# A change to a kernel

A Trainium2 kernel in raw Bass. Each change is traced through the code before it is run; then its result is given, and at the end why.

## The inputs

The reference program's inputs, by name, type and shape:

~~~text
x: float32 [8, 128, 128]
ctx_1024: float32 [8, 128, 128]
L0_attn_in_proj_w: float32 [512, 128]
L0_attn_conv_w: float32 [256, 1, 4]
L0_attn_conv_bias: float32 [256]
L0_attn_x_proj_w: float32 [40, 256]
L0_attn_dt_proj_w: float32 [256, 8]
L0_attn_dt_proj_bias: float32 [256]
L0_attn_A_log: float32 [256, 16]
L0_attn_D_skip: float32 [256]
L0_attn_convb_w: float32 [256, 1, 4]
L0_attn_convb_bias: float32 [256]
L0_attn_x_proj_b_w: float32 [40, 256]
L0_attn_dt_proj_b_w: float32 [256, 8]
L0_attn_dt_proj_b_bias: float32 [256]
L0_attn_A_b_log: float32 [256, 16]
L0_attn_D_b_skip: float32 [256]
L0_attn_out_proj_w: float32 [128, 256]
L0_xattn_Wq: float32 [128, 128]
L0_xattn_Wk: float32 [128, 128]
L0_xattn_Wv: float32 [128, 128]
L0_xattn_Wo: float32 [128, 128]
L0_ffn_gate_w: float32 [128, 8]
L0_ffn_w1: float32 [8, 128, 512]
L0_ffn_w2: float32 [8, 512, 128]
~~~

## The kernel

This version passes the check below. Parts that the changes do not touch are left out, as marked.

~~~python
from contextlib import ExitStack
import concourse.bass as bass
from concourse import mybir
F32 = mybir.dt.float32
BF16 = mybir.dt.bfloat16
U32 = mybir.dt.uint32
ALU = mybir.AluOpType
ACT = mybir.ActivationFunctionType
AX = mybir.AxisListType
P = 128
BANK = 512
EPS = 1e-5
def decoder_layer_kernel(nc, x, ctx_1024, in_proj_w, conv_w, conv_bias, x_proj_w, dt_proj_w, dt_proj_bias,
                         A_log, D_skip, convb_w, convb_bias, x_proj_b_w, dt_proj_b_w, dt_proj_b_bias,
                         A_b_log, D_b_skip, out_proj_w, Wq, Wk, Wv, Wo, gate_w, w1, w2, out):
    B, S, D = x.shape
    T = B * S
    TH = T // 2
    HB = B // 2
    DI = in_proj_w.shape[0] // 2
    NH = DI // P
    N = A_log.shape[1]
    R = dt_proj_w.shape[1]
    K = conv_w.shape[2]
    PAD = K - 1
    SP = S + 2 * PAD
    B3, C0, DT0 = 3 * N, 64, 96
    XM = DT0 + R
    VB = 6
    HEADS = 16
    DH = D // HEADS
    GH = 4
    CH = 8
    LAST = 2 * B + 6
    ROUTE0 = 2 * B + 3
    E = gate_w.shape[1]
    F = w1.shape[2]
    FC = F // P
    CAP = 160
    HC = CAP // 2
    SLOTS = E * CAP
    ST = SLOTS // P
    SCALE = float(DH) ** -0.5
    assert S == P and D == P and TH == BANK and NH == 2 and CH * S == 2 * BANK
    d_slots = nc.dram_tensor("dispatched_tokens", (SLOTS + T, D), F32).ap()
    d_expert = nc.dram_tensor("expert_outputs", (SLOTS + P, D), F32).ap()
    with ExitStack() as ctx:
        def sb(name, shape, dt=F32):
            return ctx.enter_context(nc.sbuf_tensor(name, shape, dt))
        def sem(name):
            return ctx.enter_context(nc.semaphore(name))
        bank = ctx.enter_context(nc.psum_tensor("bank", [P, 8, BANK], F32))
        ident = sb("ident", [P, P])
        x_tok = sb("x_tok", [P, B, D])
        ctx_tok = sb("ctx_tok", [P, B, D])
# ... lines 56 to 72 left out
        winT = sb("winT", [P, 2 * NH, P])
        woutT = sb("woutT", [P, NH, D])
        xprojT = sb("xprojT", [P, 2, NH, XM])
        dtT = sb("dtT", [P, 2, NH, P])
        qkvT = sb("qkvT", [P, 3, D])
        woT = sb("woT", [P, HEADS // GH, D])
        diag_d = sb("diag_d", [P, 2, NH, P])
        sel = sb("sel", [B3, N, P], BF16)
        uT = sb("uT", [P, 2, NH, T])
        szT = sb("szT", [P, NH, T])
        sel_id = sb("sel_id", [B3, N])
        parts = sb("parts", [B3, 2, T], BF16)
        rows = sb("rows", [P, T])
        c_col = sb("c_col", [P, 2, B, N])
        acc = sb("acc", [P, VB, DI])
        y_part = wkT[:, :, :, :].rearrange("p a k d -> p a (k d)")
        soft_t = sb("soft_t", [P, T])
        delta = sb("delta", [P, 2, NH, T])
        du = uT
        arena = sb("arena", [P, 12, T])
        head_mask = sb("head_mask", [P, GH])
        k_maskT = sb("k_maskT", [P, B, GH, S])
        k_flat = k_maskT[:, :, :, :].rearrange("p b j k -> p (b j k)")
        v_pad = delta[:, :, :, :].rearrange("p a h t -> p (a h t)").rearrange("p (b h e) -> p b h e", b=B, h=HEADS)
        x1 = x_tok
        x2 = ctx_tok
        stats = sb("stats", [P, B, 6])
        moments = sb("moments", [P, B, 2])
        rstd = sb("rstd", [P, B])
        neg_half = sb("neg_half", [P, B])
        soft_buf = k_flat.rearrange("p (c t) -> p c t", t=T)
        soft = [[(soft_buf[:, 2 * h, :], soft_buf[:, 2 * h + 1, :], arena[:, 8 + h, :]) for h in range(NH)],
                [(soft_buf[:, 2 * h, :], soft_buf[:, 2 * h + 1, :], soft_buf[:, 2 * h, :]) for h in range(NH)]]
        soft_rest = [[soft_t[:, :], arena[:, 10, :]], [soft_t[:, :], soft_t[:, :]]]
        rmax = sb("rmax", [P, 2, CH])
        rsum = sb("rsum", [P, 2, CH])
        route = sb("route", [P, 3, B, E])
        route_b = sb("route_b", [P, 8, B])
        zeros = sb("zeros", [P, D])
        tri = sb("tri", [P, P], BF16)
        ones = sb("ones", [P, P], BF16)
        route_mask_bf = sb("route_mask_bf", [P, B, E], BF16)
        rev_e = sb("rev_e", [P, B, E])
        dump = sb("dump", [P, B])
        slot_u = sb("slot_u", [P, B], U32)
        take_u = sb("take_u", [P, B], U32)
        wk = arena[:, 8, :].rearrange("p (a k d) -> p a k d", a=2, k=K)
        u_pre = delta[:, 1, :, :]
        xi = k_flat[:, 0:B * SP].rearrange("p (b s) -> p b s", b=B)
        ctxT = arena[:, 10, :]
        dA = [[arena[:, 2 * (g % 2) + h, :] for h in range(NH)] for g in range(2)]
        dBx = [[arena[:, 4 + 2 * (g % 2) + h, :] for h in range(NH)] for g in range(2)]
        hs = [[arena[:, 8 + 2 * (g % 2) + h, :] for h in range(NH)] for g in range(2)]
        wo_pad = arena[:, 11, 0:BANK].rearrange("p (h e) -> p h e", h=HEADS)
        rests = soft_t[0:2 * N, :]
        y_rest = arena[:, 0, 0:BANK]
        yzT = uT[:, 0, :, :]
        res1 = arena[:, 8, :].rearrange("p (b d) -> p b d", b=B)
        x1T = arena[:, 9, :]
        qT = arena[:, 10, :]
        prob = [arena[:, c, :].rearrange("p (h k) -> p h k", h=CH) for c in range(3)]
        probT = [arena[:, 3 + c, :].rearrange("p (h k) -> p h k", h=CH) for c in range(2)]
        outT = [arena[:, 6, BANK * c:BANK * c + BANK] for c in range(2)]
        res2 = arena[:, 8, :].rearrange("p (b d) -> p b d", b=B)
        x2T = arena[:, 9, :]
        xe = arena[:, 0:2, :].rearrange("p a t -> p (a t)")[:, 0:SLOTS].rearrange("p (j d) -> p j d", j=ST)
        xeT = arena[:, 2:4, :].rearrange("p a t -> p (a t)")[:, 0:SLOTS]
        eoT = [arena[:, 9, CAP * k:CAP * k + CAP] for k in range(2)]
        hid = [arena[:, 4 + e, 0:FC * CAP].rearrange("p (c s) -> p c s", c=FC) for e in range(2)]
        eo = arena[:, 6:8, :].rearrange("p a (e s d) -> p (a e) s d", s=2, d=D)
        back = arena[:, 10, :].rearrange("p (b d) -> p b d", b=B)
        res3 = arena[:, 8, :].rearrange("p (b d) -> p b d", b=B)
        y_out = arena[:, 11, :].rearrange("p (b d) -> p b d", b=B)
        mamba_in = [(conv_w, conv_bias, x_proj_w, dt_proj_w, dt_proj_bias, A_log, D_skip),
                    (convb_w, convb_bias, x_proj_b_w, dt_proj_b_w, dt_proj_b_bias, A_b_log, D_b_skip)]
        def col(vec, h):
            return vec_cols[:, NH * vec + h:NH * vec + h + 1]
        x_in, win_in, small_in, wout_in = sem("x_in"), sem("win_in"), sem("small_in"), sem("wout_in")
        conv_w_in, small_gp_in = sem("conv_w_in"), sem("small_gp_in")
        ctx_in, attn_w_in, moe_w_in = sem("ctx_in"), sem("attn_w_in"), sem("moe_w_in")
        full = [sem(f"bank{i}_full") for i in range(8)]
        read = [sem(f"bank{i}_read") for i in range(8)]
        dve, act, pool = sem("dve_steps"), sem("act_steps"), sem("pool_steps")
        ident_ok, consts_ok, dtw_ok, pads_ok = sem("ident_ok"), sem("consts_ok"), sem("dtw_ok"), sem("pads_ok")
        wk_ok, diag_ok, sel_ok, head_mask_ok = sem("wk_ok"), sem("diag_ok"), sem("sel_ok"), sem("head_mask_ok")
        dt_rows_ok, parts_ok, a_exp, a_ok = sem("dt_rows_ok"), sem("parts_ok"), sem("a_exp"), sem("a_ok")
        rest_added, sel_id_ok = sem("rest_added"), sem("sel_id_ok")
        xpad_ok, conv_ok, silu_ok, e_used = sem("xproj_pad_ok"), sem("conv_ok"), sem("silu_ok"), sem("e_used")
        soft_in, delta_ok, du_ok = sem("softplus_terms"), sem("delta_ok"), sem("du_ok")
        b_bc, b_sb = sem("b_broadcast"), sem("b_in_sbuf")
        u_used = sem("u_used")
        dA_ok, dBx_ok, scanned = sem("dA_ok"), sem("dBx_ok"), sem("scanned")
        turned, acc_ok, part_ok, added = sem("turned"), sem("acc_ok"), sem("y_part_ok"), sem("added")
        var_ok, rstd_ok, x1_ok, x2_ok = sem("var_ok"), sem("rstd_ok"), sem("x1_ok"), sem("x2_ok")
        exp_ok, sums_ok, prob_ok = sem("exp_ok"), sem("sums_ok"), sem("prob_ok")
        av_half = sem("av_half")
        wo_pad_ok, v_zero = sem("wo_pad_ok"), sem("v_zero")
        gate_d, gate_exp, route_mask = sem("gate_shifted"), sem("gate_exp"), sem("route_mask")
        slots_ok, zero_ok, dispatched = sem("slots_ok"), sem("zero_ok"), sem("dispatched")
        xe_in = [sem(f"xe_in{k}") for k in range(2)]
        take_ok, eo_out, y_ok, stored = sem("take_ok"), sem("eo_out"), sem("y_ok"), sem("stored")
        gathered = [sem(f"gathered_pair{k}") for k in range(B // 2)]
        plan = [("xT0", 0), ("xT1", 1), ("winT", 2), ("wkT0", 3)]
        plan += [("xi0", 0), ("xi1", 1), ("xproj", 6), ("u0_0", 4), ("u0_1", 5), ("dtw", 7), ("wkT1", 0), ("woutT", 1)]
        plan += [("x0_0", 2), ("x0_1", 3), ("qkv", 6), ("z00", 0), ("z01", 1), ("z10", 7), ("z11", 4), ("woT", 5)]
        plan += [("c0", 4)]
        plan += [(f"d0{h}{th}", 2 * h + th) for h in range(NH) for th in range(2)]
        plan += [("skip0_0", 7), ("skip0_1", 4), ("skip0_2", 5), ("y_rest", 6), ("u1_0", 2), ("u1_1", 3)]
        scan_from = len(plan)
        plan += [("x1_0", 7), ("x1_1", 7)]
        plan += [(f"d1{h}{th}", 7) for h in range(NH) for th in range(2)]
        plan += [("c1", 7), ("skip1_0", 7), ("skip1_1", 7), ("skip1_2", 7)]
        plan += [(f"yT{h}{th}", 2 * th + h) for th in range(2) for h in range(NH)]
        plan += [("ctxT0", 6), ("ctxT1", 7)]
        plan += [("o0", 4), ("o1", 5), ("k0", 0), ("v0", 1), ("k1", 2), ("v1", 3)]
        plan += [("x1T0", 6), ("q0", 4), ("x1T1", 7), ("s0", 0, 2), ("q1", 5), ("s1", 2, 2)]
        for i in range(LAST):
            if 1 <= i < 2 * B - 1:
# ... lines 191 to 201 left out
        for e in range(E + 2):
            plan += [(f"h{e}", 2 * (e % 2), 2)] if e < E else []
            plan += [(f"eoT{e - 1}", 4 + (e - 1) % 2)] if 1 <= e <= E else []
            plan += [(f"eo{e - 2}", 6 + e % 2)] if e >= 2 else []
        where, before, holder, uses = {}, {}, [None] * 8, [0] * 8
        for n, (name, i, *width) in enumerate(plan):
            if n == scan_from:
                held_at_scan, holder = holder[0:6], [None] * 6 + holder[6:8]
            banks = range(i, i + (width or [1])[0])
            where[name] = (i, uses[i])
            before[name] = sorted({holder[k] for k in banks} - {None})
            uses[i] += 1
            for k in banks:
                holder[k] = name
        def wait_read(eng, name):
            i, n = where[name]
            eng.wait_ge(read[i], n + 1)
        def to_fill(pe, name):
            for old in before[name]:
                wait_read(pe, old)
            return bank[:, where[name][0], :]
        def filled(name, last):
            last.then_inc(full[where[name][0]], 1)
        def to_read(eng, name):
            i, n = where[name]
            eng.wait_ge(full[i], n + 1)
            return bank[:, i, :]
        def was_read(name, last):
            last.then_inc(read[where[name][0]], 1)
        ROWS_AT, C_AT, D_AT, SKIP_AT = (0, 2), 8, (4, 5, 6, 7), (9, 10, 11)
        EXP_AT, REST_AT, ADD_AT, LN_AT, DELTA_AT, DU_AT = (7, 9), (8, 10), (9, 11), 11, (12, 13), (13, 14)
        def half(th):
            return slice(TH * th, TH * th + TH)
        def group(g):
            return slice(HB * g, HB * g + HB)
        def tiles(ap, n):
            return ap.rearrange("p (a c) -> p a c", a=n)
        def split_rests(eng, link, dr, th):
            cols = half(th)
            link(eng.tensor_copy(parts[0:2 * N, dr, cols], rests[:, cols]))
            link(eng.tensor_tensor(rests[0:N, cols], rests[0:N, cols], parts[0:N, dr, cols], ALU.subtract))
            eng.tensor_copy(parts[0:N, dr, cols], rests[0:N, cols]).then_inc(parts_ok, 1)
# ... lines 244 to 283 left out
        def _(gp):
            steps = [0]
            def link(ins):
                steps[0] += 1
                ins.then_inc(pool, 1)
                gp.wait_ge(pool, steps[0])
# ... lines 290 to 304 left out
            gp.wait_ge(attn_w_in, 64)
            gp.tensor_copy(wo_pad[:, :, 0:DH], wqkvo[:, 3, :].rearrange("p (h e) -> p h e", h=HEADS)).then_inc(wo_pad_ok, 1)
            gp.memset(zeros[:, :], 0.0).then_inc(consts_ok, 1)
            gp.memset(neg_half[:, :], -0.5).then_inc(consts_ok, 1)
# ... lines 309 to 312 left out
            gp.iota(rev_e[:, :, :], pattern=[[0, B], [-1, E]], base=E, channel_multiplier=0,
                    allow_small_or_imprecise_dtypes=True).then_inc(consts_ok, 1)
            gp.iota(dump[:, :], pattern=[[S, B]], base=SLOTS, channel_multiplier=1,
                    allow_small_or_imprecise_dtypes=True).then_inc(consts_ok, 1)
            wait_read(gp, "xproj")
            for dr in range(2):
# ... lines 319 to 326 left out
            def add_rest(dr, h):
                gp.wait_ge(e_used, NH * dr + h + 1)
                relu = soft[dr][h][1]
                if dr == 0:
                    for th in range(2):
                        wait_read(gp, f"d0{h}{th}")
                gp.tensor_tensor(relu, relu, soft_rest[dr][h], ALU.add).then_inc(rest_added, 1)
            add_rest(0, 0)
            def dbx_step(g, slot, dr, restarts=False):
                gp.wait_ge(b_sb, g + 1)
                for h in range(NH):
                    if isinstance(g, int) and g == 0:
                        gp.wait_ge(du_ok, h + 1)
                    if not isinstance(g, int) or g >= 2:
                        gp.wait_ge(scanned, NH * (g - 2) + h + 1)
                    if restarts:
                        edge = (S - 1) * dr
                        link(gp.memset(tiles(dA[slot][h], B)[:, :, edge:edge + 1], 0.0))
                    gp.tensor_tensor(dBx[slot][h], du[:, dr, h, :], b_row[:, slot, :], ALU.mult).then_inc(dBx_ok, 1)
            for g in range(N):
                dbx_step(g, g % 2, 0, restarts=g < 2)
# ... lines 348 to 350 left out
                if g in DELTA_AT:
# ... lines 352 to 354 left out
                    gp.wait_ge(rest_added, 1 + h + 1)
                    gp.tensor_tensor(delta[:, 1, h, :], relu, ln, ALU.add).then_inc(delta_ok, 1)
            gp.wait_ge(du_ok, 2 * NH)
            for j in range(2):
# ... lines 359 to 362 left out
            def rstd_of(norm, g):
                gp.wait_ge(var_ok, B * norm + HB * g + HB)
                link(gp.tensor_scalar(rstd[:, group(g)], moments[:, group(g), 1], EPS, None, ALU.add))
                gp.tensor_tensor(rstd[:, group(g)], rstd[:, group(g)], neg_half[:, group(g)],
                                 ALU.pow).then_inc(rstd_ok, 1)
            def rstds(norm):
                for g in range(2):
                    rstd_of(norm, g)
            gp.wait_ge(dA_ok, NH * 2 * N)
            gp.memset(v_pad[:, :, :, DH:32], 0.0).then_inc(v_zero, 1)
            rstds(0)
            for i in range(2 * B):
                gp.wait_ge(sums_ok, i + 1)
                gp.tensor_tensor(prob[i % 3], prob[i % 3], rsum[:, i % 2, :].unsqueeze(2).to_broadcast([P, CH, S]),
                                 ALU.mult).then_inc(prob_ok, 1)
            rstds(1)
            gp.wait_ge(zero_ok, 32)
            for g in range(2):
                gp.wait_ge(slots_ok, g + 1)
                for b in range(HB * g, HB * g + HB):
                    gp.indirect_dma_start(d_slots, bass.IndirectOffsetOnAxis(slot_u[:, b:b + 1], 0),
                                          x2[:, b, :], None).then_inc(dispatched, 16)
            gp.wait_ge(take_ok, 2)
            gp.wait_ge(eo_out, 16 * (E // 2))
# ... lines 387 to 391 left out
        def _(sc):
            def evacuate(name, dst, rearranged=lambda ap: ap, func=ACT.Copy, **how):
                was_read(name, sc.activation(dst, rearranged(to_read(sc, name)), func, **how))
            evacuate("xT1", xT[:, group(1), PAD:PAD + S], lambda ap: tiles(ap, HB))
# ... lines 396 to 399 left out
            def silu_u(dr):
                for th in range(2):
                    evacuate(f"u{dr}_{th}", uT[:, dr, 0, half(th)], func=ACT.Silu, bias=col(dr, 0))
                sc.wait_ge(conv_ok, dr + 1)
                sc.activation(uT[:, dr, 1, :], u_pre[:, dr, :], ACT.Silu, bias=col(dr, 1)).then_inc(silu_ok, 1)
            wait_read(sc, "xproj")
            silu_u(0)
            evacuate("dtw", dtT[DT0:XM, :, :, :].rearrange("p a h e -> p (a h) e"),
                     lambda ap: tiles(ap, 2 * NH)[DT0:XM, :, :])
            def copy_rows(dr, th):
                sc.activation(rows[C0:XM, half(th)], to_read(sc, f"x{dr}_{th}")[C0:XM, :],
                              ACT.Copy).then_inc(dt_rows_ok, 1)
            def copy_c(dr):
                evacuate(f"c{dr}", c_col[:, dr, :, :], lambda ap: tiles(ap[:, 0:B * N], B))
            def absolute(dr, h, th):
                sc.activation(soft[dr][h][0][:, half(th)], to_read(sc, f"d{dr}{h}{th}"), ACT.Abs,
                              bias=col(2 + dr, h)).then_inc(act, 1)
            def exp_abs(dr, h):
                e = soft[dr][h][0]
                sc.wait_ge(act, 2 * NH * dr + 2 * h + 2)
                sc.activation(e, e, ACT.Exp, scale=-1.0).then_inc(soft_in, 1)
            def log_one_plus(dr, h):
                e, _, ln = soft[dr][h]
                sc.wait_ge(soft_in, 2 * NH * dr + NH)
                if dr:
                    sc.wait_ge(e_used, NH * dr + h + 1)
                sc.activation(ln, e, ACT.Ln, bias=1.0).then_inc(soft_in, 1)
# ... lines 427 to 444 left out
            def y_parts(g, n, slot, dr):
                sc.wait_ge(turned, 4 * g + 4)
                if not isinstance(g, int) or g >= 2:
                    sc.wait_ge(added, g - 1)
                for b in range(VB, B):
                    at = DI * (b - VB)
                    last = sc.activation(y_part[:, slot, at:at + DI], bank[:, 5, at:at + DI], ACT.Copy,
                                         scale=c_col[:, dr, b, bass.ds(n, 1)])
                last.then_inc(part_ok, 1)
            def scan_step(g, n, slot, dr):
                sc.wait_ge(b_bc, g + 1)
                if not isinstance(g, int) or g >= 2:
                    sc.wait_ge(dBx_ok, NH * (g - 1))
                sc.activation(b_row[:, slot, :], bank[:, 0:2, :].rearrange("p a t -> p (a t)"),
                              ACT.Copy).then_inc(b_sb, 1)
                inner = slice(1 - dr, S - dr)
                for h in range(NH):
                    if isinstance(g, int) and g == 0:
# ... lines 463 to 465 left out
                    sc.activation(tiles(dA[slot][h], B)[:, :, inner], tiles(delta[:, dr, h, :], B)[:, :, inner],
                                  ACT.Exp, scale=a_neg[:, dr, h, bass.ds(n, 1)]).then_inc(dA_ok, 1)
            sc.wait_ge(a_ok, 1)
            wait_read(sc, "c0")
            for pair in range(VB // 2):
                evacuate(f"skip0_{pair}", acc[:, 2 * pair:2 * pair + 2, :], lambda ap: tiles(ap, 2))
            for g in range(N):
# ... lines 473 to 481 left out
                if g - 2 in D_AT:
                    h, th = D_AT.index(g - 2) // 2, D_AT.index(g - 2) % 2
                    absolute(1, h, th)
                    evacuate(f"d1{h}{th}", soft[1][h][1][:, half(th)], func=ACT.Relu, bias=col(3, h))
                if g in EXP_AT:
                    exp_abs(1, EXP_AT.index(g))
                if g == LN_AT:
                    for h in range(NH):
                        log_one_plus(1, h)
            sc.wait_ge(delta_ok, 2 * NH)
            for j in range(2):
                scan_step(N + j, j, j, 1)
                y_parts(N + j - 2, N + j - 2, j, 0)
            with sc.Fori(1, N // 2, 1) as i:
                for j in range(2):
                    scan_step(N + 2 * i + j, 2 * i + j, j, 1)
                    y_parts(N + 2 * i + j - 2, 2 * i + j - 2, j, 1)
            for j in range(2):
                y_parts(2 * N - 2 + j, N - 2 + j, j, 1)
            evacuate("y_rest", y_rest)
            for g in range(2):
                evacuate(f"ctxT{g}", ctxT[:, half(g)])
            for g in range(2):
                sc.wait_ge(head_mask_ok, 1)
                src = tiles(to_read(sc, f"k{g}"), HB)
                for j in range(GH):
                    last = sc.activation(k_maskT[:, group(g), j, :], src, ACT.Copy, scale=head_mask[:, j:j + 1])
                was_read(f"k{g}", last)
                evacuate(f"v{g}", v_pad[:, group(g), :, 0:DH].rearrange("p b h e -> p (b h) e"),
                         lambda ap: tiles(ap, HB * HEADS))
            evacuate("x1T1", x1T[:, half(1)])
            evacuate("q1", qT[:, half(1)])
            def route_exp(g):
                sc.wait_ge(gate_d, g + 1)
                sc.activation(route[:, 1, group(g), :], route[:, 0, group(g), :], ACT.Exp).then_inc(gate_exp, 1)
            for i in range(LAST):
                if i < 2 * B:
                    wait_read(sc, f"s{i}")
                    sc.activation(prob[i % 3], prob[i % 3], ACT.Exp, scale=SCALE).then_inc(exp_ok, 1)
                if 2 <= i < 2 * B + 2:
                    c = i - 2
                    to_read(sc, f"pT{c}")
                    if c >= 2:
                        if c % 2:
                            to_read(sc, f"av{c // 2 - 1}")
                        else:
                            sc.wait_ge(av_half, c // 2)
                    was_read(f"pT{c}", sc.activation(probT[c % 2].rearrange("p h k -> p (h k)"),
                                                     bank[:, 4:6, :].rearrange("p a t -> p (a t)"), ACT.Copy))
                if i % 2 == 0 and 4 <= i < 2 * B + 4:
                    b = i // 2 - 2
                    if b >= 2:
                        to_read(sc, f"wo{b - 2}")
                    evacuate(f"av{b}", outT[b % 2])
                if i == ROUTE0 + 1:
                    route_exp(0)
            evacuate("x2T1", x2T[:, half(1)])
            route_exp(1)
            evacuate("xeT0", xeT[:, 0:BANK])
            evacuate("xeT2", xeT[:, 2 * BANK:SLOTS], lambda ap: ap[:, 0:SLOTS - 2 * BANK])
            for e in range(E):
                to_read(sc, f"h{e}")
                if e >= 2:
                    to_read(sc, f"eoT{e - 2}")
                i = where[f"h{e}"][0]
                was_read(f"h{e}", sc.activation(
                    hid[e % 2], bank[:, i:i + 2, :].rearrange("p a (c s) -> p (a c) s", c=2)[:, :, 0:CAP], ACT.Relu))
        @block.tensor
        def _(pe):
            def turn(dst, src):
                return pe.transpose(dst, src, ident[0:src.shape[0], 0:src.shape[0]])
            def turn_group(name, sources):
                dst = to_fill(pe, name)
                for n, src in enumerate(sources):
                    last = turn(dst[0:src.shape[1], src.shape[0] * n:src.shape[0] * (n + 1)], src)
                filled(name, last)
            pe.wait_ge(ident_ok, 1)
# ... lines 559 to 569 left out
            def project_in(name, c, th):
                dst = to_fill(pe, name)
                filled(name, pe.matmul(dst, winT[:, c, :], xT[:, group(th), PAD:PAD + S], start=True, stop=True))
            for th in range(2):
                project_in(f"xi{th}", 1, th)
            def conv(dr):
                wait_read(pe, f"wkT{dr}")
                for th in range(2):
                    dst = to_fill(pe, f"u{dr}_{th}")
                    for k in range(K):
                        off = k if dr == 0 else 2 * PAD - k
                        last = pe.matmul(dst, wkT[:, dr, k, :], xT[:, group(th), off:off + S],
                                         start=(k == 0), stop=(k == K - 1))
                    filled(f"u{dr}_{th}", last)
            pe.wait_ge(small_in, 16 * 8)
            dst = to_fill(pe, "xproj")
            RX = R + 2 * N
# ... lines 587 to 597 left out
            def project_rows(dr, th):
                wait_read(pe, f"u{dr}_{th}")
                pe.wait_ge(silu_ok, dr + 1)
                dst = to_fill(pe, f"x{dr}_{th}")
                for h in range(NH):
                    last = pe.matmul(dst[0:XM, :], xprojT[:, dr, h, :], uT[:, dr, h, half(th)],
                                     start=(h == 0), stop=(h == NH - 1))
                filled(f"x{dr}_{th}", last)
            def turn_c(dr):
                pe.wait_ge(dt_rows_ok, 2 * dr + 2)
                dst = to_fill(pe, f"c{dr}")
                for b in range(B):
                    last = pe.transpose(dst[:, N * b:N * b + N], rows[C0:C0 + N, S * b:S * b + S],
                                        ident[C0:C0 + N, C0:C0 + N])
                filled(f"c{dr}", last)
            def project_delta(dr, h, th):
                pe.wait_ge(dt_rows_ok, 2 * dr + th + 1)
                dst = to_fill(pe, f"d{dr}{h}{th}")
                filled(f"d{dr}{h}{th}", pe.matmul(dst, dtT[DT0:XM, dr, h, :], rows[DT0:XM, half(th)],
                                                  start=True, stop=True))
# ... lines 618 to 649 left out
            def to_all(dr, n, done):
                for th in range(2):
                    last = pe.matmul(bank[:, th, :], sel[:, bass.ds(n, 1), :].rearrange("p a m -> p (a m)"),
                                     parts[:, dr, half(th)], start=True, stop=True)
                last.then_inc(done, 1)
            def add_part(g, slot):
                pe.wait_ge(part_ok, g + 1)
                return pe.matmul(bank[:, 6, :], ident[:, :], y_part[:, slot, :], start=False, stop=False,
                                 skip_group_check=True)
# ... lines 659 to 708 left out
            for j in range(2):
                scan_step(2 * N - 2 + j, j, None)
            add_part(2 * N - 2, 0)
            filled("y_rest", add_part(2 * N - 1, 1))
# ... lines 713 to 715 left out
            for th in range(2):
                if th:
                    wait_read(pe, "y_rest")
                for h in range(NH):
                    sources = [acc[:, b, P * h:P * h + P] if b < VB else
                               y_rest[:, DI * (b - VB) + P * h:DI * (b - VB) + P * h + P]
                               for b in range(HB * th, HB * th + HB)]
# ... lines 723 to 737 left out
            def turn_x1(g):
                pe.wait_ge(x1_ok, HB * (g + 1))
                turn_group(f"x1T{g}", [x1[:, b, :] for b in range(HB * g, HB * g + HB)])
            def queries(g):
                wait_read(pe, f"x1T{g}")
                dst = to_fill(pe, f"q{g}")
                filled(f"q{g}", pe.matmul(dst, qkvT[:, 0, :], x1T[:, half(g)], start=True, stop=True))
            for g in range(2):
                wait_read(pe, f"ctxT{g}")
                dst = to_fill(pe, f"k{g}")
                filled(f"k{g}", pe.matmul(dst, qkvT[:, 1, :], ctxT[:, half(g)], start=True, stop=True))
                dst = to_fill(pe, f"v{g}")
                for b in range(HB):
                    t0 = TH * g + S * b
                    last = pe.matmul(dst[:, D * b:D * b + D], ctxT[:, t0:t0 + S], qkvT[:, 2, :],
                                     start=True, stop=True)
                filled(f"v{g}", last)
            def scores(i):
                b, c = i // 2, i % 2
                to_fill(pe, f"s{i}")
                wait_read(pe, f"k{b // HB}")
                wait_read(pe, f"q{b // HB}")
                for g in (2 * c, 2 * c + 1):
                    rows = slice(32 * g, 32 * g + 32)
                    last = pe.matmul(bank[:, g, :], qT[rows, S * b:S * b + S],
                                     k_maskT[rows, b, :, :].rearrange("p j k -> p (j k)"), start=True, stop=True)
                filled(f"s{i}", last)
            def turn_probs(i):
                pe.wait_ge(prob_ok, i + 1)
                to_fill(pe, f"pT{i}")
                for h in range(CH):
                    last = turn(bank[:, 4 + h // 4, S * (h % 4):S * (h % 4) + S], prob[i % 3][:, h, :])
                filled(f"pT{i}", last)
            def weigh_values(i):
                b, c = i // 2, i % 2
                wait_read(pe, f"v{b // HB}")
                wait_read(pe, f"pT{i}")
                dst = bank[:, where[f"av{b}"][0], :] if c else to_fill(pe, f"av{b}")
                for h in range(CH * c, CH * c + CH):
                    g, j = h // GH, h % GH
                    last = pe.matmul(dst[32 * j:32 * j + 32, S * g:S * g + S], v_pad[:, b, h, :],
                                     probT[c][:, h % CH, :], start=True, stop=True)
                if not c:
                    last.then_inc(av_half, 1)
                else:
                    filled(f"av{b}", last)
            def gate_logits(g):
                pe.wait_ge(x2_ok, HB * (g + 1))
                turn_group(f"x2T{g}", [x2[:, b, :] for b in range(HB * g, HB * g + HB)])
                pe.wait_ge(moe_w_in, 48)
                dst = to_fill(pe, f"logits{g}")
                wait_read(pe, f"x2T{g}")
                for b in range(HB):
                    t0 = TH * g + S * b
                    last = pe.matmul(dst[:, E * b:E * b + E], x2T[:, t0:t0 + S], gate[:, :], start=True, stop=True)
                filled(f"logits{g}", last)
            def count_tokens(g):
# ... lines 795 to 798 left out
                first = HB * g
                pe.matmul(dst[:, 0:HB * E], tri[:, :], masks[:, E * first:E * (first + HB)], start=True, stop=False,
                          skip_group_check=True)
                for ago in range(1, first + HB):
                    skipped = max(ago - first, 0)
                    last = pe.matmul(dst[:, E * skipped:E * HB], ones[:, :],
                                     masks[:, E * (first + skipped - ago):E * (first + HB - ago)],
                                     start=False, stop=(ago == first + HB - 1), skip_group_check=True)
                filled(f"count{g}", last)
            pe.wait_ge(v_zero, 1)
# ... lines 809 to 862 left out
        def _(ve):
            steps = [0]
            def link(ins):
                steps[0] += 1
                ins.then_inc(dve, 1)
                ve.wait_ge(dve, steps[0])
            def evacuate(name, dst, rearranged=lambda ap: ap):
                was_read(name, ve.tensor_copy(dst, rearranged(to_read(ve, name))))
            ve.wait_ge(win_in, 16)
            ve.wait_ge(conv_w_in, 32)
            for dr in range(2):
                for k in range(K):
                    ve.tensor_scalar(wk[:, dr, k, :], win[:, 0, :], cw[:, dr, 0, k:k + 1], None,
                                     ALU.mult).then_inc(wk_ok, 1)
                if dr == 0:
                    evacuate("xT0", xT[:, group(0), PAD:PAD + S], lambda ap: tiles(ap, HB))
            def conv(dr):
                pre = tiles(u_pre[:, dr, :], B)
                for k in range(K):
                    off = k if dr == 0 else 2 * PAD - k
                    src, tap = xi[:, :, off:off + S], cw[:, dr, 1, k:k + 1]
                    if k == 0:
                        link(ve.tensor_scalar(pre, src, tap, None, ALU.mult))
                    else:
                        last = ve.scalar_tensor_tensor(pre, src, tap, pre, ALU.mult, ALU.add)
                        if k < K - 1:
                            link(last)
                last.then_inc(conv_ok, 1)
            for th in range(2):
                wait_read(ve, f"xi{th}")
            ve.wait_ge(pads_ok, 4)
            conv(0)
            src = to_read(ve, "xproj")
            by_j = src[:, 0:(R + 2 * N) * 2 * NH].rearrange("p (j m) -> p j m", j=2 * NH)
            xp_j = xprojT[:, :, :, :].rearrange("p a h m -> p (a h) m")
            ve.wait_ge(xpad_ok, 1)
            for r in range(3):
                ve.tensor_copy(xp_j[:, :, N * r:N * r + N], by_j[:, :, R:R + N])
            ve.tensor_copy(xp_j[:, :, C0:C0 + N], by_j[:, :, R + N:R + 2 * N])
            ve.tensor_copy(xp_j[:, :, DT0:XM], by_j[:, :, 0:R])
            was_read("xproj", ve.tensor_copy(vec_cols[:, :], src[:, 256:256 + 6 * NH]))
            evacuate("wkT1", wkT[:, 1, :, :], lambda ap: tiles(ap, K))
            evacuate("woutT", woutT[:, :, :], lambda ap: tiles(ap[:, 0:NH * P], NH))
            wait_read(ve, "xproj")
            ve.tensor_reduce(sel_id[:, :], ident[0:B3, 0:B3].rearrange("p (r n) -> p n r", r=3), AX.X,
                             ALU.add).then_inc(sel_id_ok, 1)
            ve.tensor_reduce(head_mask[:, :], ident[:, :].rearrange("p (g j i) -> p j g i", g=4, j=GH),
                             AX.XY, ALU.add).then_inc(head_mask_ok, 1)
            conv(1)
            def split_rows(dr, th):
                cols = half(th)
                src = to_read(ve, f"x{dr}_{th}")
                link(ve.tensor_copy(parts[:, dr, cols], src[0:B3, :]))
                ve.wait_ge(dt_rows_ok, 2 * dr + th + 1)
                was_read(f"x{dr}_{th}", ve.tensor_tensor(rests[:, cols], src[0:2 * N, :],
                                                         parts[0:2 * N, dr, cols], ALU.subtract))
                if dr:
                    wait_read(ve, f"x{dr}_{th}")
                    split_rests(ve, link, dr, th)
            def log1p_rest(dr, h):
                ve.wait_ge(parts_ok, 2 * dr + 2)
                e, rest = soft[dr][h][0], soft_rest[dr][h]
                ve.wait_ge(soft_in, 2 * NH * dr + h + 1)
                link(ve.tensor_scalar(rest, e, 1.0, -1.0, ALU.add, ALU.add))
                ve.tensor_tensor(rest, e, rest, ALU.subtract).then_inc(e_used, 1)
            def weigh_u(dr, h):
                ve.wait_ge(delta_ok, NH * dr + h + 1)
                ve.wait_ge(u_used, dr + 1)
                ve.tensor_tensor(du[:, dr, h, :], delta[:, dr, h, :], uT[:, dr, h, :], ALU.mult).then_inc(du_ok, 1)
            for th in range(2):
                split_rows(0, th)
            for h in range(NH):
                for th in range(2):
                    src = to_read(ve, f"d0{h}{th}")
                    ve.wait_ge(act, 2 * h + th + 1)
                    was_read(f"d0{h}{th}", ve.tensor_scalar(soft[0][h][1][:, half(th)], src, col(2, h), 0.0,
                                                            ALU.add, ALU.max))
            ve.wait_ge(a_exp, 1)
            ve.tensor_scalar(a_neg[:, :, :, :], a_neg[:, :, :, :], -1.0, None, ALU.mult).then_inc(a_ok, 1)
            for h in range(NH):
                log1p_rest(0, h)
            ve.wait_ge(e_used, NH)
            relu = soft[0][1][1]
            link(ve.tensor_tensor(relu, relu, soft_rest[0][1], ALU.add))
            for h in range(NH):
                _, relu, ln = soft[0][h]
                ve.wait_ge(soft_in, NH + h + 1)
                if h == 0:
                    ve.wait_ge(rest_added, 1)
                ve.tensor_tensor(delta[:, 0, h, :], relu, ln, ALU.add).then_inc(delta_ok, 1)
                weigh_u(0, h)
            def scan_step(g, slot, dr):
                for h in range(NH):
                    ve.wait_ge(dA_ok, NH * g + h + 1)
                    ve.wait_ge(dBx_ok, NH * g + h + 1)
                    if not isinstance(g, int) or g >= 2:
                        ve.wait_ge(turned, 4 * (g - 1))
                    o, a, v = hs[slot][h], dA[slot][h], dBx[slot][h]
                    if dr:
                        o, a, v = o[:, ::-1], a[:, ::-1], v[:, ::-1]
                    ve.tensor_tensor_scan(o, a, v, 0.0, ALU.mult, ALU.add).then_inc(scanned, 1)
            def sum_y(g, n, dr):
                for b in range(VB):
                    ve.wait_ge(turned, 4 * g + b // 2 + 1)
                    if isinstance(g, int) and g == 0:
                        wait_read(ve, f"skip0_{b // 2}")
                    else:
                        ve.wait_ge(acc_ok, VB * (g - 1) + b + 1)
                    at = DI * (b % 2)
                    ve.scalar_tensor_tensor(acc[:, b, :], bank[:, 2 + b // 2, at:at + DI],
                                            c_col[:, dr, b, bass.ds(n, 1)], acc[:, b, :],
                                            ALU.mult, ALU.add).then_inc(acc_ok, 1)
            wait_read(ve, "c0")
            for g in range(N):
# ... lines 977 to 981 left out
                if g - 1 in SKIP_AT:
                    k = SKIP_AT.index(g - 1)
                    src = tiles(to_read(ve, f"skip1_{k}"), 2)
                    ve.wait_ge(acc_ok, VB * g)
                    pair = acc[:, 2 * k:2 * k + 2, :]
                    was_read(f"skip1_{k}", ve.tensor_tensor(pair, src, pair, ALU.add))
                    wait_read(ve, f"skip1_{k}")
                if g in REST_AT:
# ... lines 990 to 1004 left out
            for th in range(2):
                for h in range(NH):
                    wait_read(ve, f"z{h}{th}")
                    src = to_read(ve, f"yT{h}{th}")
                    was_read(f"yT{h}{th}", ve.tensor_tensor(yzT[:, h, half(th)], src, szT[:, h, half(th)], ALU.mult))
            def moments_of(res, b):
                link(ve.bn_stats(stats[:, b, :], res[:, b, :]))
                ve.bn_aggr(moments[:, b, :], stats[:, b, :]).then_inc(var_ok, 1)
            def normalize(res, dst, norm, g, done):
                ve.wait_ge(rstd_ok, 2 * norm + g + 1)
                for b in range(HB * g, HB * g + HB):
                    ve.tensor_scalar(dst[:, b, :], res[:, b, :], moments[:, b, 0:1], rstd[:, b:b + 1],
                                     ALU.subtract, ALU.mult).then_inc(done, 1)
            for g in range(2):
                src = tiles(to_read(ve, f"o{g}"), HB)
                was_read(f"o{g}", ve.tensor_tensor(res1[:, group(g), :], src, x_tok[:, group(g), :], ALU.add))
                wait_read(ve, f"o{g}")
                for b in range(HB * g, HB * g + HB):
                    moments_of(res1, b)
            normalize(res1, x1, 0, 0, x1_ok)
            evacuate("x1T0", x1T[:, half(0)])
            normalize(res1, x1, 0, 1, x1_ok)
            evacuate("q0", qT[:, half(0)])
            def shift_scores(i):
                c = i % 2
                to_read(ve, f"s{i}")
                src = bank[:, 2 * c:2 * c + 2, :].rearrange("p a (j k) -> p (a j) k", j=GH)
                if i >= 3:
                    to_read(ve, f"pT{i - 3}")
                if i >= 2:
                    wait_read(ve, f"s{i - 2}")
                link(ve.tensor_reduce(rmax[:, c, :], src, AX.X, ALU.max))
                was_read(f"s{i}", ve.tensor_tensor(prob[i % 3], src, rmax[:, c, :].unsqueeze(2).to_broadcast([P, CH, S]),
                                                   ALU.subtract))
            def sum_exps(i):
                ve.wait_ge(exp_ok, i + 1)
                if i >= 2:
                    ve.wait_ge(prob_ok, i - 1)
                link(ve.tensor_reduce(rsum[:, i % 2, :], prob[i % 3], AX.X, ALU.add))
                ve.reciprocal(rsum[:, i % 2, :], rsum[:, i % 2, :]).then_inc(sums_ok, 1)
            def over_e(ap):
                return ap.unsqueeze(2).to_broadcast([P, HB, E])
            def choose_expert(g):
                bs = group(g)
                top, chosen = (route_b[:, k, bs] for k in (0, 1))
                shifted, scratch = route[:, 0, bs, :], route[:, 2, bs, :]
                logits = tiles(to_read(ve, f"logits{g}")[:, 0:HB * E], HB)
                link(ve.tensor_reduce(top, logits, AX.X, ALU.max))
                ve.tensor_tensor(shifted, logits, over_e(top), ALU.subtract).then_inc(gate_d, 1)
                was_read(f"logits{g}", ve.tensor_tensor(scratch, logits, over_e(top), ALU.is_ge))
                wait_read(ve, f"logits{g}")
                link(ve.tensor_tensor(scratch, scratch, rev_e[:, bs, :], ALU.mult))
                link(ve.tensor_reduce(chosen, scratch, AX.X, ALU.max))
                ve.tensor_tensor(route_mask_bf[:, bs, :], rev_e[:, bs, :], over_e(chosen),
                                 ALU.is_equal).then_inc(route_mask, 1)
            def place_tokens(g):
# ... lines 1061 to 1063 left out
                ve.wait_ge(route_mask, g + 1)
                counts = tiles(to_read(ve, f"count{g}")[:, 0:HB * E], HB)
                was_read(f"count{g}", ve.tensor_tensor(scratch, counts, route_mask_bf[:, bs, :], ALU.mult))
                wait_read(ve, f"count{g}")
                link(ve.tensor_reduce(place, scratch, AX.X, ALU.add))
                ve.tensor_scalar(fits, place, float(CAP), None, ALU.is_le)
                link(ve.scalar_tensor_tensor(slot, chosen, -float(CAP), place, ALU.mult, ALU.add))
                link(ve.tensor_scalar(take, slot, float(CAP * E - 1 - SLOTS), None, ALU.add))
                link(ve.scalar_tensor_tensor(slot, slot, float(CAP * E - 1), dump[:, bs], ALU.add, ALU.subtract))
                link(ve.tensor_tensor(slot, slot, fits, ALU.mult))
                ve.tensor_tensor(slot_u[:, bs], slot, dump[:, bs], ALU.add).then_inc(slots_ok, 1)
                link(ve.tensor_tensor(take, take, fits, ALU.mult))
                ve.tensor_scalar(take_u[:, bs], take, float(SLOTS), None, ALU.add).then_inc(take_ok, 1)
                ve.wait_ge(gate_exp, g + 1)
                link(ve.tensor_reduce(total, e_exp, AX.X, ALU.add))
                link(ve.reciprocal(p_top, total))
                link(ve.tensor_tensor(p_top, p_top, fits, ALU.mult))
            for i in range(LAST + 1):
                if i < 2 * B:
# ... lines 1083 to 1085 left out
                if i % 2 == 0 and 6 <= i < 2 * B + 6:
                    b = i // 2 - 3
                    src = to_read(ve, f"wo{b}")
                    was_read(f"wo{b}", ve.tensor_tensor(res2[:, b, :], src[:, 0:D], x1[:, b, :], ALU.add))
                    wait_read(ve, f"wo{b}")
# ... lines 1091 to 1116 left out
_INS = ["x", "ctx_1024", "L0_attn_in_proj_w", "L0_attn_conv_w", "L0_attn_conv_bias", "L0_attn_x_proj_w",
# ... lines 1118 to 1121 left out
def kernel(**inputs):
# ... lines 1123 to 1128 left out
    for name in _INS:
        a = _np.ascontiguousarray(inputs[name])
        arrays[f"in_{name}"] = a
        args.append(nc.dram_tensor(f"in_{name}", a.shape, _mybir.dt.from_np(a.dtype), kind="ExternalInput").ap())
    shape = inputs["x"].shape
    args.append(nc.dram_tensor("out_0", shape, _mybir.dt.from_np(_np.dtype("float32")), kind="ExternalOutput").ap())
# ... lines 1135 to 1138 left out
~~~

## The check

Each version is built for the chip and then run in the instruction-level simulator with its race detector on. The run must end, and the outputs must be finite and agree with the reference within bounds. A version can fail by a data race, a semaphore race, a deadlock, NaN or inf, wrong values, a read of memory that it has not written, or a refusal by the build. The simulator fills memory that was never written with NaN and refuses most reads of bytes that still belong to an earlier tile.

## Change 1, to the kernel above

~~~diff
--- before.py
+++ after.py
@@ -91,6 +91,7 @@
         du = uT
         arena = sb("arena", [P, 12, T])
         head_mask = sb("head_mask", [P, GH])
+        group_mask = sb("group_mask", [P, HEADS // GH])
         k_maskT = sb("k_maskT", [P, B, GH, S])
         k_flat = k_maskT[:, :, :, :].rearrange("p b j k -> p (b j k)")
         v_pad = delta[:, :, :, :].rearrange("p a h t -> p (a h t)").rearrange("p (b h e) -> p b h e", b=B, h=HEADS)
@@ -129,7 +130,7 @@
         yzT = uT[:, 0, :, :]
         res1 = arena[:, 8, :].rearrange("p (b d) -> p b d", b=B)
         x1T = arena[:, 9, :]
-        qT = arena[:, 10, :]
+        q_maskT = uT[:, :, :, :].rearrange("p a h t -> p (a h) t")
         prob = [arena[:, c, :].rearrange("p (h k) -> p h k", h=CH) for c in range(3)]
         probT = [arena[:, 3 + c, :].rearrange("p (h k) -> p h k", h=CH) for c in range(2)]
         outT = [arena[:, 6, BANK * c:BANK * c + BANK] for c in range(2)]
@@ -164,6 +165,7 @@
         dA_ok, dBx_ok, scanned = sem("dA_ok"), sem("dBx_ok"), sem("scanned")
         turned, acc_ok, part_ok, added = sem("turned"), sem("acc_ok"), sem("y_part_ok"), sem("added")
         var_ok, rstd_ok, x1_ok, x2_ok = sem("var_ok"), sem("rstd_ok"), sem("x1_ok"), sem("x2_ok")
+        q_first_ok = sem("q_first_ok")
         exp_ok, sums_ok, prob_ok = sem("exp_ok"), sem("sums_ok"), sem("prob_ok")
         av_half = sem("av_half")
         wo_pad_ok, v_zero = sem("wo_pad_ok"), sem("v_zero")
@@ -502,15 +504,22 @@
             for g in range(2):
                 evacuate(f"ctxT{g}", ctxT[:, half(g)])
             for g in range(2):
-                sc.wait_ge(head_mask_ok, 1)
+                sc.wait_ge(head_mask_ok, 2)
                 src = tiles(to_read(sc, f"k{g}"), HB)
                 for j in range(GH):
                     last = sc.activation(k_maskT[:, group(g), j, :], src, ACT.Copy, scale=head_mask[:, j:j + 1])
                 was_read(f"k{g}", last)
                 evacuate(f"v{g}", v_pad[:, group(g), :, 0:DH].rearrange("p b h e -> p (b h) e"),
                          lambda ap: tiles(ap, HB * HEADS))
+            def mask_queries(half_tokens, groups):
+                src = to_read(sc, f"q{half_tokens}")
+                for g in groups:
+                    last = sc.activation(q_maskT[:, g, half(half_tokens)], src, ACT.Copy,
+                                         scale=group_mask[:, g:g + 1])
+                was_read(f"q{half_tokens}", last)
+            mask_queries(0, (2, 3))
             evacuate("x1T1", x1T[:, half(1)])
-            evacuate("q1", qT[:, half(1)])
+            mask_queries(1, range(HEADS // GH))
             def route_exp(g):
                 sc.wait_ge(gate_d, g + 1)
                 sc.activation(route[:, 1, group(g), :], route[:, 0, group(g), :], ACT.Exp).then_inc(gate_exp, 1)
@@ -756,11 +765,13 @@
                 b, c = i // 2, i % 2
                 to_fill(pe, f"s{i}")
                 wait_read(pe, f"k{b // HB}")
-                wait_read(pe, f"q{b // HB}")
+                if i:
+                    wait_read(pe, f"q{b // HB}")
+                else:
+                    pe.wait_ge(q_first_ok, 1)
                 for g in (2 * c, 2 * c + 1):
-                    rows = slice(32 * g, 32 * g + 32)
-                    last = pe.matmul(bank[:, g, :], qT[rows, S * b:S * b + S],
-                                     k_maskT[rows, b, :, :].rearrange("p j k -> p (j k)"), start=True, stop=True)
+                    last = pe.matmul(bank[:, g, :], q_maskT[:, g, S * b:S * b + S],
+                                     k_maskT[:, b, :, :].rearrange("p j k -> p (j k)"), start=True, stop=True)
                 filled(f"s{i}", last)
             def turn_probs(i):
                 pe.wait_ge(prob_ok, i + 1)
@@ -908,6 +919,9 @@
                              ALU.add).then_inc(sel_id_ok, 1)
             ve.tensor_reduce(head_mask[:, :], ident[:, :].rearrange("p (g j i) -> p j g i", g=4, j=GH),
                              AX.XY, ALU.add).then_inc(head_mask_ok, 1)
+            ve.tensor_reduce(group_mask[:, :], ident[:, :].rearrange("p (g r) -> p g r", r=GH * DH),
+                             AX.X, ALU.add).then_inc(head_mask_ok, 1)
+            ve.wait_ge(head_mask_ok, 2)
             conv(1)
             def split_rows(dr, th):
                 cols = half(th)
@@ -1024,7 +1038,10 @@
             normalize(res1, x1, 0, 0, x1_ok)
             evacuate("x1T0", x1T[:, half(0)])
             normalize(res1, x1, 0, 1, x1_ok)
-            evacuate("q0", qT[:, half(0)])
+            src = to_read(ve, "q0")
+            for g in range(2):
+                last = ve.tensor_scalar(q_maskT[:, g, half(0)], src, group_mask[:, g:g + 1], None, ALU.mult)
+            last.then_inc(q_first_ok, 1)
             def shift_scores(i):
                 c = i % 2
                 to_read(ve, f"s{i}")
~~~

### Trace

1. The diff, hunk by hunk.
   - New SBUF buffer `group_mask` [P, 4].
   - `qT` (arena plane 10) becomes `q_maskT`, a view of `uT` as [P, 4, T].
   - New semaphore `q_first_ok`.
   - ScalarE waits `head_mask_ok` at 2. It masks groups 2 and 3 of `q0` before `x1T1`, then all four groups of `q1`.
   - `scores` contracts over 128 partitions of `q_maskT` and `k_maskT`; its first call waits `q_first_ok` instead of the `q0` read.
   - VectorE builds `group_mask` and waits `head_mask_ok` at 2.
   - VectorE's `evacuate("q0", ...)` becomes two `tensor_scalar` writes of groups 0 and 1, ending in `q_first_ok`.

2. Shapes. `TH == BANK` gives TH = 512 and T = 1024; S = 128 gives B = 8. DH = 128/16 = 8, so GH*DH = 32. `ident` viewed as "p (g r) -> p g r" and summed over r gives 1 where p//32 == g. The old `head_mask` is 1 where (p%32)//8 == j. A product of the two masks over 128 partitions leaves the eight rows of head 4g+j, which is what rows 32g..32g+31 of the old `qT` gave. The output is still [128, 512] in bank g. Values agree.

3. Who writes `group_mask` before it is read? VectorE reduces it with `.then_inc(head_mask_ok, 1)`, the second printed increment, and then waits for 2. ScalarE also waits for 2. Both increments come from VectorE, a strict FIFO, so both masks exist in either reader.

4. `q_maskT` lies on live `uT` storage. Is anything still reading it? Planes 0 and 1 are `yzT`, the source of the output projection, whose matmuls are among the left-out lines. VectorE passes `to_read(ve, f"o{g}")` for g = 0 and 1 before writing planes 0 and 1 of half 0. The half 1 writes by ScalarE follow `q1` full; `q1` follows `x1T1`, which follows `x1_ok` at 8, which follows VectorE's `o1` wait. Planes 2 and 3 are `du[:, 1]`, read by GpSimd in `dbx_step`. Its last products feed the scans, and ScalarE's `sc.wait_ge(turned, 4 * g + 4)` for the last g comes after those scans. The alias is closed by these chains.

5. First trips of `scores`. At i = 0, b = 0 and c = 0, so planes 0 and 1 are read at columns 0..127; both are VectorE writes and `q_first_ok` sits on the second. At i = 1, c = 1 reads planes 2 and 3; `wait_read(pe, "q0")` is met by ScalarE's `was_read` on its second activation. At i = 7, b = 3 still uses half 0. At i = 8, b = 4 waits `q1`, whose four planes ScalarE wrote before its increment; i = 15 reads columns 896..1023 of the same half. Every plane has a writer and a wait.

6. Can the new order hang? Plan order is `x1T0`, `q0`, `x1T1`, `s0`, `q1`, `s1`. ScalarE now waits for `q0` before evacuating `x1T1`. `q0` needs only `x1T0` read by VectorE and the previous holder of bank 4, `o0`, read by VectorE. `x1T1` then needs `x1_ok`, which VectorE supplies without ScalarE. `s0` needs `q_first_ok`, which VectorE supplies after `q0` is full. `q1` needs `x1T1` read, which ScalarE supplies after its two masks. No cycle appears.

7. Reuse of bank 4. `q0`'s read count is now raised only by ScalarE, while VectorE reads the same bank. Could a later fill overwrite it under VectorE? TensorE waits `q_first_ok` in `scores(0)`, behind VectorE's second read. The placements of the later fills are in omitted plan lines, but `where` and `before` still apply to them. Any fill issued after `scores(0)` has both readers behind it. The write against the reads is ordered.

8. The two readers of bank 4 against each other. ScalarE runs `src = to_read(sc, f"q{half_tokens}")` and then two activations with all 128 partitions of `bank[:, 4, :]` as input. VectorE runs `src = to_read(ve, "q0")` and two `tensor_scalar` ops on the same 128 × 512 words. Both wait only for the same value of `full[4]`. ScalarE waits on nothing that VectorE does after its `q0` reads, and VectorE's `q_first_ok` is waited on only by TensorE. ScalarE's `read[4]` increment is not waited on by VectorE either. Are the accesses in different quadrants or banks? No: same bank, all four quadrants.

9. Do two reads count? The Trainium skill's PSUM page says that two engines on one bank × quadrant at once raise `PSUM_COLLISION`, ScalarE read against VectorE read included, and that colliding readers mostly get wrong data. It says the hardware does not arbitrate. A missing order between two reads is therefore a conflict here, though it would be harmless in SBUF.

10. Can timing keep them apart? `q0` becomes full after VectorE's `x1T0` copy. VectorE meanwhile does four 128-column normalizations, then reads bank 4. By the skill's ScalarE cost table a 512-column PSUM read takes about (172 + 512)/1.2 = 570 ns, so two activations occupy about 1.1 µs from `q0` full. VectorE's four short ops are likely to end inside that window. Nothing in the code forces separation in any case.

11. How the older code treats shared banks. For `d0{h}{th}`, ScalarE's `absolute` increments `act` and VectorE does `ve.wait_ge(act, 2 * h + th + 1)` before reading. For `x{dr}_{th}`, VectorE's first copy reads partitions below B3 while ScalarE reads from 64 up, which are different quadrants when B3 ≤ 64. The new `q0` pair has neither kind of separation.

12. Operand legality. ScalarE and VectorE may read fp32 PSUM; `group_mask[:, g:g + 1]` is a legal [P, 1] scalar, and `q_maskT` is fp32 in SBUF. The new buffer adds 16 bytes of data per partition.

13. Weighing. Masks, aliases, matmul waits and bank refill all close. The remaining fault is the unordered pair of reads of PSUM bank 4 by ScalarE and VectorE on the same quadrants, likely to overlap in time. The forecast is a bank conflict reported as a data race; the doubt is whether the detector counts read against read.

Verdict before the run: it fails with a data race (chance of passing: 30 in 100).

### Result

The version failed with a data race.

~~~text
PsumBankConflict: PSUM bank conflict (core 0): Activation READ(bank) and the earlier DVE READ(bank) both use PSUM bank 4, partitions 0-31, and nothing orders them: the earlier instruction is DVE instruction #354 and engine Activation is only synchronized with DVE instructions through #348.
Prior Instruction I-3372 : DVE TensorScalarPtr out=[dt.float32@uT_set+1024:[[4096, 128], [1, 512]]] in=[dt.float32@bank_set+2048:[[4096, 128], [1, 512]], dt.float32@group_mask_set+1:[[4, 128], [1, 1]]] op0=AluOpType.mult reverse0=False op1=AluOpType.bypass reverse1=False apply_transpose=False is_tensor_scalar_addr=False is_scalar_tensor_tensor=False is_tensor_tensor_scan=False negate_second_output=False  update:S[q_first_ok]++1
Current Instruction I-846 : ACT Activation wait:S[bank4_full]>=6 out=[dt.float32@uT_set+2048:[[4096, 128], [1, 512]]] in=[dt.float32@bank_set+2048:[[4096, 128], [1, 512]], 0, dt.float32@group_mask_set+2:[[4, 128], [1, 1]], 0] func=ActivationFunctionType.Copy 
~~~

## Trying a fix

Step 8 found it. DVE #354, the `tensor_scalar` carrying `q_first_ok`, and ACT I-846, masking group 2 behind only `bank4_full` >= 6, both read bank 4. ScalarE knows DVE only through #348. It must wait for `q_first_ok`; `q1` has only ScalarE as reader.

~~~diff
--- before.py
+++ after.py
@@ -518,4 +518,5 @@
                                          scale=group_mask[:, g:g + 1])
                 was_read(f"q{half_tokens}", last)
+            sc.wait_ge(q_first_ok, 1)
             mask_queries(0, (2, 3))
             evacuate("x1T1", x1T[:, half(1)])
~~~

ScalarE's first `q0` read now follows VectorE's second, and VectorE is in order, so both pairs are separated. VectorE's route to `q_first_ok` needs nothing that ScalarE does after this point, so no cycle forms. The single increment serves both waiters at count 1, and the later `read[4]` increment now covers both readers. The remaining risk is a hidden fault in the `uT` alias against left-out readers, which looks small. Chance of passing: 90 in 100.

The patched version passed the check.

The run confirms that one wait orders the two readers of `q0` and that no further fault shows; the patched version was not run on a chip. The patch cures the fault and keeps the whole change. It gives up the overlap of the two engines' `q0` masking, which shared bank 4 does not allow, and ScalarE's `x1T1` copy now also follows `q_first_ok`. No other place needs the same wait: `q1` has one reading engine.

## Why change 1 failed

The rule is on the Trainium skill's PSUM page: two engines on one bank × quadrant at once collide, read against read included, and colliding readers mostly get wrong data. By that page the fault is real on the chip whenever the two reads overlap; that was not run. Before the change, `evacuate("q0", qT[:, half(0)])` made VectorE the only reader of `q0`, so the wait on its fill was enough.

The trace in hindsight. Steps 8 and 9 decided it, and both hold. The result settles the doubt in step 13: the detector counts read against read. The patched version shows that the rest of the change meets the check, as steps 2 to 7 argued. Step 4 rested partly on the left-out output projection lines and step 7 on left-out plan lines. The overlap in step 10 was an estimate that no run measured.

To carry over. When a second engine starts reading a PSUM tile that one engine used to evacuate, check that a semaphore orders the two readers or that they use different banks or different quadrants; a shared wait on the fill does neither.
